# Residual and layer-norm stage of a fused attention and feed-forward kernel: paired statistics, one square root and one reciprocal per trip, with the vector and scalar instruction order rearranged

A Trainium2 kernel in raw Bass, reviewed for correctness before it was run.

## The reference

~~~python
import numpy as np
import jax
import jax.numpy as jnp
def _softmax(x, axis=-1):
    return jax.nn.softmax(x, axis=axis)
def _gelu(x):
    return jax.nn.gelu(x, approximate=True)
def _silu(x):
    return jax.nn.silu(x)
def _sigmoid(x):
    return jax.nn.sigmoid(x)
def _layernorm(x, axis=-1, eps=1e-05):
    m = jnp.mean(x, axis=axis, keepdims=True)
    v = jnp.var(x, axis=axis, keepdims=True)
    return (x - m) / jnp.sqrt(v + eps)
def _scatter_add(tgt, idx, src, axis=0):
    return tgt.at[idx].add(src)
def _segment_sum(src, seg, n):
    return jax.ops.segment_sum(src, seg, n)
kernel_name = 'mk_sandwich_d1_jaxref_r4_e679bc'
def setup_inputs(seed: int=0):
    np.random.seed(seed)
    _w = jnp.asarray
    def _L0_attn_setup():
        import jax, jax.numpy as jnp
        import numpy as np
        HIDDEN = 512
        N_HEADS = 16
        HEAD_DIM = HIDDEN // N_HEADS
        BATCH = 2
        SEQ = 512
        key = jax.random.key(seed)
        ks = jax.random.split(key, 9)
        std = HIDDEN ** (-0.5)
        inp = {'hidden_states': jax.random.normal(ks[0], (BATCH, SEQ, HIDDEN), dtype=jnp.float32), 'q_w': jax.random.normal(ks[1], (HIDDEN, HIDDEN), dtype=jnp.float32) * std, 'k_w': jax.random.normal(ks[2], (HIDDEN, HIDDEN), dtype=jnp.float32) * std, 'v_w': jax.random.normal(ks[3], (HIDDEN, HIDDEN), dtype=jnp.float32) * std, 'o_w': jax.random.normal(ks[4], (HIDDEN, HIDDEN), dtype=jnp.float32) * std, 'q_b': jnp.zeros((HIDDEN,), dtype=jnp.float32), 'k_b': jnp.zeros((HIDDEN,), dtype=jnp.float32), 'v_b': jnp.zeros((HIDDEN,), dtype=jnp.float32), 'o_b': jnp.zeros((HIDDEN,), dtype=jnp.float32)}
        return inp
    _L0_attn_in = _L0_attn_setup()
    def _L0_ffn_setup():
        import jax, jax.numpy as jnp
        import numpy as np
        HIDDEN = 512
        INTER = 2048
        BATCH, LOCAL_SEQ = (2, 1024)
        key = jax.random.key(seed)
        k1, k2, k3 = jax.random.split(key, 3)
        h_shard = jax.random.normal(k1, (BATCH, LOCAL_SEQ, HIDDEN), dtype=jnp.float32)
        w_gate_up = jax.random.normal(k2, (2 * INTER, HIDDEN), dtype=jnp.float32) * 0.02
        w_down = jax.random.normal(k3, (HIDDEN, INTER), dtype=jnp.float32) * 0.02
        return {'h_shard': h_shard, 'w_gate_up': w_gate_up, 'w_down': w_down}
    _L0_ffn_in = _L0_ffn_setup()
    _d = {'L0_attn_hidden_states': _L0_attn_in['hidden_states'], 'L0_attn_q_w': _L0_attn_in['q_w'], 'L0_attn_k_w': _L0_attn_in['k_w'], 'L0_attn_v_w': _L0_attn_in['v_w'], 'L0_attn_o_w': _L0_attn_in['o_w'], 'L0_attn_q_b': _L0_attn_in['q_b'], 'L0_attn_k_b': _L0_attn_in['k_b'], 'L0_attn_v_b': _L0_attn_in['v_b'], 'L0_attn_o_b': _L0_attn_in['o_b'], 'L0_ffn_w_gate_up': _L0_ffn_in['w_gate_up'], 'L0_ffn_w_down': _L0_ffn_in['w_down']}
    _x0 = _d['L0_attn_hidden_states']
    _d['L0_attn_hidden_states'] = jax.random.normal(jax.random.fold_in(jax.random.key(seed), 1), (2, 1024, 512), dtype=_x0.dtype)
    del _x0
    return _d
def reference(L0_attn_hidden_states, L0_attn_q_w, L0_attn_k_w, L0_attn_v_w, L0_attn_o_w, L0_attn_q_b, L0_attn_k_b, L0_attn_v_b, L0_attn_o_b, L0_ffn_w_gate_up, L0_ffn_w_down):
    def _L0_attn_ref(hidden_states, q_w, k_w, v_w, o_w, q_b, k_b, v_b, o_b):
        import jax, jax.numpy as jnp
        import numpy as np
        HIDDEN = 512
        N_HEADS = 16
        HEAD_DIM = HIDDEN // N_HEADS
        BATCH = 2
        SEQ = 512
        b, s, _ = hidden_states.shape
        def proj(w, bias):
            y = hidden_states @ w.T + bias
            return y.reshape(b, s, N_HEADS, HEAD_DIM).transpose(0, 2, 1, 3)
        q = proj(q_w, q_b)
        k = proj(k_w, k_b)
        v = proj(v_w, v_b)
        scale = 1.0 / jnp.sqrt(jnp.float32(HEAD_DIM))
        scores = jnp.einsum('bhqd,bhkd->bhqk', q, k) * scale
        qi = jnp.arange(s)[:, None]
        ki = jnp.arange(s)[None, :]
        scores = jnp.where(ki > qi, -jnp.inf, scores)
        attn = jax.nn.softmax(scores.astype(jnp.float32), axis=-1).astype(q.dtype)
        out = jnp.einsum('bhqk,bhkd->bhqd', attn, v)
        out = out.transpose(0, 2, 1, 3).reshape(b, s, HIDDEN)
        return out @ o_w.T + o_b
    def _L0_ffn_ref(h_shard, w_gate_up, w_down):
        import jax, jax.numpy as jnp
        import numpy as np
        HIDDEN = 512
        INTER = 2048
        BATCH, LOCAL_SEQ = (2, 1024)
        batch, local_seq, hidden = h_shard.shape
        gate_up = jnp.einsum('bsh,oh->bso', h_shard, w_gate_up)
        gate, up = jnp.split(gate_up, 2, axis=-1)
        h = jax.nn.silu(gate) * up
        out = jnp.einsum('bsi,hi->bsh', h, w_down)
        return out
    x = L0_attn_hidden_states
    x = x + _layernorm(_L0_attn_ref(_layernorm(x, axis=-1), L0_attn_q_w, L0_attn_k_w, L0_attn_v_w, L0_attn_o_w, L0_attn_q_b, L0_attn_k_b, L0_attn_v_b, L0_attn_o_b), axis=-1)
    x = x + _layernorm(_L0_ffn_ref(_layernorm(x, axis=-1), L0_ffn_w_gate_up, L0_ffn_w_down), axis=-1)
    return x
_drawn_inputs = setup_inputs
def setup_inputs(seed=0):
    import zlib
    import numpy as np
    out = dict(_drawn_inputs(seed))
    spreads = {'L0_attn_q_b': (0.0, 0.1),
     'L0_attn_k_b': (0.0, 0.1),
     'L0_attn_v_b': (0.0, 0.1),
     'L0_attn_o_b': (0.0, 0.1)}
    factors = {}
    for name, (base, spread) in spreads.items():
        noise = np.random.default_rng([zlib.crc32(name.encode()), seed]).standard_normal(out[name].shape)
        drawn = base * np.exp(spread * noise) if base else spread * noise
        out[name] = jnp.asarray(drawn.astype(out[name].dtype))
    for name, factor in factors.items():
        out[name] = (out[name] * factor).astype(out[name].dtype)
    return out
~~~

## The kernel before

This version passed the check below.

Parts that the change does not touch are left out, as marked.

~~~python
import concourse.bass as bass
from concourse import mybir
from contextlib import ExitStack
import numpy as np
F32 = mybir.dt.float32
F32R = mybir.dt.float32r
BF16 = mybir.dt.bfloat16
ALU = mybir.AluOpType
ACT = mybir.ActivationFunctionType
AX = mybir.AxisListType
P = 128
BATCH, SEQ, HID = 2, 1024, 512
HEADS, HD = 16, 32
INTER = 2048
KT = HID // P
TT = SEQ // P
CH = 512
NCH = SEQ // CH
UNITS = HEADS // 2
QK_ROWS = 3 * HD
ROWS = QK_ROWS + 2
SCALE = float(1.0 / np.sqrt(np.float32(HD)))
MASKED = -1.0e30
EPS = 1e-5
RING = 4
X_SLOTS = 6
DMA = 16
CHUNKS = INTER // P
BLK = 512
BLOCKS = BATCH * SEQ // BLK
BT = BLK // P
GU = 2 * P
STEPS = [(c, kt, max(0, kt * P - c * CH)) for c in range(NCH) for kt in range((c + 1) * CH // P)]
NST = len(STEPS)
CHUNK_END = [max(j for j, s in enumerate(STEPS) if s[0] == c) for c in range(NCH)]
MAXES = [(h, t, 1) for h in range(2) for t in range(TT // 2)] + [(h, t, 2) for h in range(2) for t in range(TT // 2, TT)]
MAX_OFF = [sum(m[2] for m in MAXES[:n]) for n in range(len(MAXES))]
BANKS_MAX = sum(m[2] for m in MAXES)
EARLY = TT
PROJECT_STEP = 6
STAGE_STEP = max(j for j, st in enumerate(STEPS) if st[0] == 0 or st[1] < TT // 2)
DONE = (2, 4, 6, 8, 8, 8, 9, 11, 13, 15, 16, 16)
BEFORE = DONE[PROJECT_STEP]
COPY_STEP = 8
AT_NORM = 4
SPLIT_K = 2
STACK_DMAS = 2 * 6
ALL_UNITS = BATCH * UNITS
LAG_X = 2
AHEAD_X = 6
PROJECT_AFTER = {TT - 1: ((0, 0),), TT: ((0, 1),), 2 * TT - 3: ((1, 0),)}
# ... lines 52 to 61 left out
PER_UNIT = BANKS_MAX + 2 + NCH
OFF_PROJ = MAX_OFF[BEFORE]
AHEAD_V = 3
LAG_T = (2, 3)
FIRST_CHUNKS = (("O", 2), ("O", 5))
MID = [("V", t) for t in range(AHEAD_V)]
END = []
# ... lines 69 to 77 left out
def use_body(g):
    start = len(START) + (PER_UNIT - 2 if g >= 0 else 0)
    return start + max(g, 0) * PER_UNIT + (len(MID) if g >= UNITS else 0) - (2 if g == ALL_UNITS - 1 else 0)
USE_MID = use_body(UNITS - 1) + PER_UNIT
USE_END = use_body(ALL_UNITS - 1)
USES = USE_END + len(END)
def use_max_rows(g):
    return use_body(g) + BANKS_MAX + (2 if 0 <= g < ALL_UNITS - 2 else 0)
def use_of_p(g, c):
    return START.index(("P", (g, c)))
def use_of_xt(e):
    return START.index(("X", e))
def use_of(kind, b, t):
    if kind == "V" and b == 0:
        return START.index(("V", t))
    if kind == "V" or b == 0:
        return USE_MID + MID.index((kind, t))
    return USE_END + END.index((kind, t))
def norm_no(b, t, second):
    n = (2 * TT - 1 if t == TT - 1 else 2 * t + 2) if second else (0 if t == 0 else 2 * t - 1)
    return BATCH * TT + b * 2 * TT + n
NORMS = 3 * BATCH * TT
def at(const, per, i):
    return const if i is None else i * per + const
def build(nc, x, qk_w, v_w, o_w, v_b, o_b, gu_w, dn_w, x1_dram, out):
    ctx = ExitStack()
    with ctx:
        def sb(stack, name, shape, dt=F32):
            return stack.enter_context(nc.sbuf_tensor(name, shape, dt))
        def sem(name):
            return ctx.enter_context(nc.semaphore(name))
        xt_hi = sb(ctx, "xt_hi", [P, BATCH, KT, SEQ], F32R)
        xt_lo = sb(ctx, "xt_lo", [P, BATCH, KT, SEQ], F32R)
        ident = sb(ctx, "ident", [P, P])
        ident_bf = sb(ctx, "ident_bf", [P, P], BF16)
        mask_q = sb(ctx, "mask_q", [P, P], BF16)
        mask_k = sb(ctx, "mask_k", [P, P], BF16)
        ones = sb(ctx, "ones", [P, HD])
        eps = sb(ctx, "eps", [P, 1])
        unused = sb(ctx, "unused", [P, 1])
        stats = sb(ctx, "stats", [P, BT, 6])
        mv = sb(ctx, "mv", [P, BT, 2])
        std = sb(ctx, "std", [P, BT])
        rstd = sb(ctx, "rstd", [P, BT])
        x_in = sb(ctx, "x_in", [P, X_SLOTS, HID])
        start = ExitStack()
# ... lines 124 to 164 left out
        ps = ctx.enter_context(nc.psum_tensor("ps", [P, 8, CH], F32))
        ps_cols = ps.rearrange("p b c -> p (b c)")
        ST_BANK, ACC_BANK = RING, RING + 2
        G_BANK, U_BANK = 4, 6
# ... lines 169 to 222 left out
        def _(sp):
            sp.dma_start(v_bias[:, :], v_b.partition_broadcast(P)).then_inc(consts_loaded, DMA)
            sp.dma_start(o_bias[:, :], o_b.partition_broadcast(P)).then_inc(consts_loaded, DMA)
            def load_x(n):
# ... lines 227 to 229 left out
                elif before >= 2 * TT:
                    sp.wait_ge(x1_ready, before - 2 * TT + 1)
                elif before >= 0:
                    sp.wait_ge(xn_ready, before + 1)
                e = n % (2 * TT)
                src = x1_dram if n >= 4 * TT else x
                sp.dma_start(x_in[:, n % X_SLOTS, :], src[e * P:(e + 1) * P, :]).then_inc(x_loaded[n % X_SLOTS], DMA)
            def load_qk(g, i=None):
                if g >= 2:
                    sp.wait_ge(bank_free, at(use_body(g - 2) - PER_UNIT + 1, 2 * PER_UNIT, i))
                u = g % UNITS
                src = qk_w[u] if i is None else qk_w[bass.ds(i * 2 + u, 1)].rearrange("a p n -> (a p) n")
                sp.dma_start(qk_raw[:, g % 2, :], src).then_inc(qk_loaded[g % 2], DMA)
            def load_stack(g, c, i=None):
                s = g % 2
                cols = slice(c * CH, (c + 1) * CH)
                for h in range(2):
                    q, k = slice(h * HD, (h + 1) * HD), slice((2 + h) * HD, (3 + h) * HD)
                    for stack, rows, part in ((q_stack, q, (st_hi, st_lo, st_hi)), (k_stack, k, (st_hi, st_hi, st_lo))):
                        for n, src in enumerate(part):
                            sp.dma_start(stack[n * HD:(n + 1) * HD, s, h, cols].bitcast(F32), src[rows, c, :].bitcast(F32)).then_inc(stack_loaded[s][c], DMA)
            def body(g, i=None):
                if g + 2 < ALL_UNITS:
# ... lines 253 to 256 left out
                if g + 2 < ALL_UNITS:
                    sp.wait_ge(bank_free, at(use_body(g) + OFF_PROJ + 1, 2 * PER_UNIT, i))
                    load_stack(g + 2, 0, i)
            def residual(b, extra):
                for t in range(X_SLOTS):
                    load_x((2 + b) * TT + t)
                for t in range(TT):
                    e = b * TT + t
                    sp.wait_ge(x1_ready, e + 1)
                    sp.dma_start(x1_dram[e * P:(e + 1) * P, :], x1[:, e % 2, :]).then_inc(x1_stored[e % 2], DMA)
                    if t + X_SLOTS < TT:
                        load_x((2 + b) * TT + t + X_SLOTS)
# ... lines 269 to 278 left out
            sp.wait_ge(vo_split, 1)
            sp.wait_ge(bank_free, use_of_p(0, 0) + 1)
            load_stack(0, 0)
            for n in range(TT + X_SLOTS, 2 * TT):
                load_x(n)
            sp.wait_ge(bank_free, use_of_p(0, 1) + 1)
            load_stack(0, 1)
            sp.wait_ge(vo_split, 2)
            sp.wait_ge(bank_free, use_of_p(1, 0) + 1)
            load_stack(1, 0)
            for b in range(BATCH):
# ... lines 290 to 339 left out
            for s in range(2):
                sp.wait_ge(out_stored[s], DMA * BLOCKS * BT // 2)
        @block.gpsimd
        def _(pool):
# ... lines 344 to 362 left out
            def split(hi, lo, raw, done):
                nc.gpsimd.tensor_copy(hi, raw).then_inc(pool_hi, 1)
                made[0] += 1
                pool.wait_ge(pool_hi, made[0])
                nc.gpsimd.tensor_tensor(lo, raw, hi.bitcast(F32), ALU.subtract).then_inc(done, 1)
            def qk_rest(g, i=None):
                pool.wait_ge(qk_hi_done, at(g + 1, 2, i))
                nc.gpsimd.tensor_tensor(qk_lo[:, g % 2], qk_raw[:, g % 2, 0:KT * P], qk_hi[:, g % 2].bitcast(F32),
                                        ALU.subtract).then_inc(qk_split, 1)
            def pair_values(g, i=None):
                if g >= 2:
# ... lines 374 to 377 left out
            def gu_rest(n, i=None):
                s = n % 2
                pool.wait_ge(gu_hi_done, at(n + 1, 2, i))
                nc.gpsimd.tensor_tensor(gu_lo[:, s], gu_raw[:, s], gu_hi[:, s].bitcast(F32), ALU.subtract).then_inc(gu_split, 1)
            def dn_rest(n, i=None):
                s = n % 2
                pool.wait_ge(dn_hi_done, at(n + 1, 2, i))
                nc.gpsimd.tensor_tensor(dn_lo[:, s], dn_raw[:, s], dn_hi[:, s].bitcast(F32), ALU.subtract).then_inc(dn_split, 1)
            for n, (hi, lo) in enumerate(((vw_hi, vw_lo), (ow_hi, ow_lo))):
                pool.wait_ge(vo_hi_done, n + 1)
                nc.gpsimd.tensor_tensor(lo[:, :, :], vo_raw[:, n], hi[:, :, :].bitcast(F32), ALU.subtract).then_inc(vo_split, 1)
                if n == 0:
                    qk_rest(0)
                    qk_rest(1)
            for b in range(BATCH):
                g0 = b * UNITS
                if b == 0:
                    pool.wait_ge(bank_free, use_of("V", b, TT - 1) + 1)
                    pair_values(g0)
                with pool.Fori(0, UNITS // 2 - 1) as i:
# ... lines 398 to 411 left out
                for t in range(TT):
                    e = b * TT + t
                    n = 2 * TT + e
                    pool.wait_ge(x_loaded[n % X_SLOTS], DMA * (n // X_SLOTS + 1))
                    pool.wait_ge(y_ready, e + 1)
                    if e >= 2:
                        pool.wait_ge(x1_stored[e % 2], DMA * (e // 2))
                        pool.wait_ge(xn_ready, 2 * TT + e - 1)
                    nc.gpsimd.tensor_tensor(x1[:, e % 2, :], x_in[:, n % X_SLOTS, :], y[:, e % 2, :], ALU.add).then_inc(x1_ready, 1)
                    if b + 1 < BATCH and t == TT - 2:
                        pool.wait_ge(bank_free, use_of("V", b + 1, TT - 1) + 1)
                        pair_values(g0 + UNITS)
                    if b + 1 == BATCH and t == 2:
                        gu_rest(1)
                    if b + 1 == BATCH and t == 5:
                        dn_rest(0)
            with pool.Fori(0, BLOCKS * CHUNKS // 2 - 1) as i:
                for s in range(2):
                    gu_rest(s + 2, i)
                    dn_rest(s + 1, i)
            dn_rest(BLOCKS * CHUNKS - 1)
        @block.scalar
        def _(act):
            def root(n, slot, tiles=1):
                act.wait_ge(var_ready, n + 1 if tiles == 1 else NORMS + tiles * (n + 1 - NORMS))
                nc.scalar.activation(std[:, slot:slot + tiles], mv[:, slot:slot + tiles, 1], ACT.Sqrt, bias=eps[:, :]).then_inc(std_ready, 1)
            def hi_of_xt(b, t, use):
                act.wait_ge(bank_full, use + 1)
                nc.scalar.activation(xt_hi[:, b, :, t * P:(t + 1) * P], ps[:, use % RING].rearrange("p (k c) -> p k c", k=KT),
                                     ACT.Copy).then_inc(xt_hi_ready, 1)
            def hi_of_proj(g, c, use, i=None):
                if use is None:
                    act.wait_ge(late_full, at(g, 2, i))
                else:
                    act.wait_ge(bank_full, at(use + 1, 2 * PER_UNIT, i))
                bank = ACC_BANK if use is None else use % RING
                if g >= 1:
                    act.wait_ge(stack_loaded[(g - 1) % 2][c], at(DMA * STACK_DMAS * ((g - 1) // 2 + 1), DMA * STACK_DMAS, i))
                nc.scalar.activation(st_hi[:, c, :], ps[:, bank], ACT.Identity, bias=qk_raw[:, g % 2, KT * P:]).then_inc(st_hi_ready, 1)
            def hi_of_vo(n, hi):
                act.wait_ge(vo_loaded[n], DMA)
                nc.scalar.activation(hi[:, :, :], vo_raw[:, n], ACT.Copy).then_inc(vo_hi_done, 1)
            def hi_of_qk(g, i=None):
                s = g % 2
                act.wait_ge(qk_loaded[s], at(DMA * (g // 2 + 1), DMA, i))
                nc.scalar.activation(qk_hi[:, s].rearrange("p k n -> p (k n)"), qk_raw[:, s, 0:KT * P], ACT.Copy).then_inc(qk_hi_done, 1)
            def exps(g, j, i=None):
                c, kt, off = STEPS[j]
                for h in range(2):
                    act.wait_ge(score_full, at(2 * NST * g + 2 * j + h + 1, 4 * NST, i))
                    if g * NST + j >= 2 and h == 0:
                        act.wait_ge(p_used, at(NST * g + j - 1, 2 * NST, i))
                    nc.scalar.activation(probs[:, j % 2, h, 0:CH - off], ps[:, ST_BANK + h, 0:CH - off], ACT.Exp,
                                         scale=SCALE).then_inc(p_ready, 1)
            def copy_acc(g, c, i=None):
                act.wait_ge(p_used, at(NST * g + CHUNK_END[c] + 1, 2 * NST, i))
                if g and c == 0:
                    act.wait_ge(normalised, at(NCH * g, 2 * NCH, i))
                rows = slice(c * 2 * HD, (c + 1) * 2 * HD)
                nc.scalar.activation(outs[rows, :], ps[0:2 * HD, ACC_BANK + c], ACT.Copy).then_inc(acc_read, 1)
                nc.scalar.activation(sums[rows, :], ps[2 * HD:4 * HD, ACC_BANK + c], ACT.Copy).then_inc(acc_read, 1)
            def hi_of_attn(b, c):
                g = (b + 1) * UNITS - 1
                act.wait_ge(late_full, g)
                act.wait_ge(normalised, NCH * g + c + 1)
                cols = slice(c * CH, (c + 1) * CH)
                nc.scalar.activation(xt_hi[:, b, KT - 1, cols], attn[:, KT - 1, cols], ACT.Copy).then_inc(attn_hi_ready, 1)
            def max_rows(g, use, i=None):
                for c in range(NCH):
                    act.wait_ge(bank_full, at(use + c + 1, 2 * PER_UNIT, i))
                    nc.scalar.activation(q_stack[QK_ROWS:ROWS, g % 2, 0, c * CH:(c + 1) * CH], ps[0:2, (use + c) % RING], ACT.Copy).then_inc(m_rows0, 1)
            def body(g, i=None):
                use = use_body(g)
                projected = g + 2 < ALL_UNITS
                for j in range(NST if g >= 0 else 0):
                    exps(g, j, i)
                    if projected and j == 1:
                        hi_of_qk(g + 2, i)
                    if projected and j == STAGE_STEP:
                        hi_of_proj(g + 2, 0, use + OFF_PROJ, i)
                    if j == (COPY_STEP if g < ALL_UNITS - 1 else CHUNK_END[0] + 2):
                        copy_acc(g, 0, i)
                    if g == ALL_UNITS - 1 and j == NST - 2:
                        hi_of_attn(g // UNITS, 0)
                if g >= 0:
                    copy_acc(g, 1, i)
                if g + 1 < ALL_UNITS:
                    max_rows(g + 1, use_max_rows(g), i)
                if projected:
                    hi_of_proj(g + 2, 1, None, i)
            def residual(b, extra):
                lag = LAG_T[b]
                for t in range(TT + lag):
                    if t < TT:
                        root(norm_no(b, t, False), 0)
                    if 1 <= t <= TT:
                        root(norm_no(b, t - 1, True), 1)
                    if t >= lag:
                        hi_of_xt(b, t - lag, use_of("T", b, t - lag))
                    extra(t)
            act.wait_ge(consts_loaded, 2 * DMA)
            act.wait_ge(consts_made, 1)
            for e in range(2 * TT + LAG_X):
                if e < 2 * TT:
                    root(e, e % 2)
                if e >= LAG_X:
                    d = e - LAG_X
                    hi_of_xt(d // TT, d % TT, use_of_xt(d))
                    for g, c in PROJECT_AFTER.get(d, ()):
                        hi_of_proj(g, c, use_of_p(g, c))
                if e == 3:
                    hi_of_vo(0, vw_hi)
                elif e in (4, 5):
                    hi_of_qk(e - 4)
                elif e == 6:
                    hi_of_vo(1, ow_hi)
            body(-1)
            def hi_of_gu(n, i=None):
                s = n % 2
                act.wait_ge(gu_loaded[s], at(DMA * (n // 2 + 1), DMA, i))
                if n >= 2:
                    act.wait_ge(gu_full, at(2 * n - 2, 4, i))
                nc.scalar.activation(gu_hi[:, s], gu_raw[:, s], ACT.Copy).then_inc(gu_hi_done, 1)
            def hi_of_dn(n, i=None):
                s = n % 2
                act.wait_ge(dn_loaded[s], at(DMA * (n // 2 + 1), DMA, i))
                if n >= 2:
                    act.wait_ge(down_done, at(n - 1, 2, i))
                nc.scalar.activation(dn_hi[:, s], dn_raw[:, s], ACT.Copy).then_inc(dn_hi_done, 1)
            def silus(n, i=None):
                s = n % 2
                act.wait_ge(gu_full, at(2 * n + 1, 4, i))
                if n >= 2:
                    act.wait_ge(h_ready, at(n - 1, 2, i))
                nc.scalar.activation(silu[:, s, :], ps[:, G_BANK + s], ACT.Silu).then_inc(silu_ready, 1)
            def first_chunks(t):
# ... lines 548 to 553 left out
            for b in range(BATCH):
                g0 = b * UNITS
                for s in range(2) if b else ():
                    act.wait_ge(x1_stored[s], DMA * b * TT // 2)
                nc.scalar.activation(unused[:, :], eps[:, :], ACT.Exp)
                with act.Fori(0, UNITS // 2 - 1) as i:
                    for s in range(2):
                        body(g0 + s, i)
                body(g0 + UNITS - 2)
                body(g0 + UNITS - 1)
                for c in range(NCH - 1 if b + 1 == BATCH else 0, NCH):
                    hi_of_attn(b, c)
                if b + 1 == BATCH:
                    hi_of_gu(0)
                residual(b, first_chunks if b + 1 == BATCH else lambda t: None)
            def chunk(n, i=None):
                if n >= 2:
                    silus(n, i)
                if n < BLOCKS * CHUNKS - 2:
                    hi_of_gu(n + 2, i)
                if n < BLOCKS * CHUNKS - 1:
                    hi_of_dn(n + 1, i)
            for blk in range(BLOCKS):
                n0 = blk * CHUNKS
                chunk(n0)
                if blk:
                    root(NORMS + blk - 1, 0, BT)
                chunk(n0 + 1)
                with act.Fori(0, CHUNKS // 2 - 2) as i:
                    chunk(n0 + 2, i)
                    chunk(n0 + 3, i)
                chunk(n0 + CHUNKS - 2)
                chunk(n0 + CHUNKS - 1)
            root(NORMS + BLOCKS - 1, 0, BT)
        @block.vector
        def _(vec):
            n_dve = [0]
            def step(ins):
                n_dve[0] += 1
                ins.then_inc(dve, 1)
                vec.wait_ge(dve, n_dve[0])
            def moments(src, slot):
                step(nc.vector.bn_stats(stats[:, slot, :], src))
                nc.vector.bn_aggr(mv[:, slot, :], stats[:, slot, :]).then_inc(var_ready, 1)
            def normed(dst, src, n, slot):
                vec.wait_ge(std_ready, n + 1)
                step(nc.vector.reciprocal(rstd[:, slot:slot + 1], std[:, slot:slot + 1]))
                return nc.vector.tensor_scalar(dst, src, mv[:, slot, 0:1], rstd[:, slot:slot + 1], ALU.subtract, ALU.mult)
            tiles_lo = [0]
            def lo_of_xt(b, t, use):
                tiles_lo[0] += 1
                vec.wait_ge(xt_hi_ready, tiles_lo[0])
                cols = slice(t * P, (t + 1) * P)
                nc.vector.tensor_tensor(xt_lo[:, b, :, cols], ps[:, use % RING].rearrange("p (k c) -> p k c", k=KT),
                                        xt_hi[:, b, :, cols].bitcast(F32), ALU.subtract).then_inc(bank_free, 1)
            def lo_of_proj(g, c, use, i=None, banks=2):
                vec.wait_ge(st_hi_ready, at(NCH * g + c + 1, 2 * NCH, i))
                bank, free = (ACC_BANK, late_free) if use is None else (use % RING, bank_free)
                nc.vector.scalar_tensor_tensor(st_lo[:, c, :], ps[:, bank], qk_raw[:, g % 2, KT * P:], st_hi[:, c, :].bitcast(F32),
                                               ALU.add, ALU.subtract).then_inc(free, banks)
            def values(b, t):
                use = use_of("V", b, t)
                vec.wait_ge(bank_full, use + 1)
                if b and t == 0:
                    vec.wait_ge(v_paired, b * UNITS)
                nc.vector.tensor_tensor(v[:, t, :], ps[:, use % RING], v_bias[:, :], ALU.add).then_inc(bank_free, 1)
            def maxima(tiles, use, i=None):
                for n in tiles:
                    h, t, banks = MAXES[n]
                    first = use + MAX_OFF[n]
                    vec.wait_ge(bank_full, at(first + banks, 2 * PER_UNIT, i))
                    scores = ps_cols[:, first % RING * CH:first % RING * CH + (t + 1) * P]
                    nc.vector.reduce_max(m_full[:, t, h:h + 1], scores, AX.X).then_inc(bank_free, banks)
            def negated(g, use, i=None):
                vec.wait_ge(bank_free, at(use, 2 * PER_UNIT, i))
                nc.vector.tensor_scalar(m_cols[:, :, 0:2, 0], m_full[:, :, :], -1.0, None, ALU.mult).then_inc(dve_unit, 1)
                vec.wait_ge(dve_unit, at(g + 1, 2, i))
                nc.vector.scalar_tensor_tensor(m_cols[:, :, 0:2, 1], m_full[:, :, :], -1.0, m_cols[:, :, 0:2, 0].bitcast(F32),
                                               ALU.mult, ALU.subtract).then_inc(m_ready, 1)
            def max_rows(g, use, i=None):
                for c in range(NCH):
                    vec.wait_ge(bank_full, at(use + c + 1, 2 * PER_UNIT, i))
                    vec.wait_ge(m_rows0, at(NCH * g + c + 1, 2 * NCH, i))
                    nc.vector.tensor_copy(q_stack[QK_ROWS:ROWS, g % 2, 1, c * CH:(c + 1) * CH], ps[HD:HD + 2, (use + c) % RING]).then_inc(bank_free, 1)
            def normalise(g, i=None):
                vec.wait_ge(acc_read, at(2 * NCH * (g + 1), 4 * NCH, i))
                nc.vector.reciprocal(sums[:, :], sums[:, :]).then_inc(inverted, 1)
                vec.wait_ge(inverted, at(g + 1, 2, i))
                rows = slice((g % 2) * 2 * HD, (g % 2 + 1) * 2 * HD)
                k = g % UNITS // 2
                for c in range(NCH):
                    part = slice(c * 2 * HD, (c + 1) * 2 * HD)
                    dst = attn[rows, k, c * CH:(c + 1) * CH] if i is None else \
                        attn[rows, bass.ds(i + k, 1), c * CH:(c + 1) * CH].rearrange("p a c -> p (a c)")
                    nc.vector.tensor_tensor(dst, outs[part, :], sums[part, :], ALU.mult).then_inc(normalised, 1)
            def normalise_last(g, c):
                vec.wait_ge(acc_read, 2 * (NCH * g + c + 1))
                part, cols = slice(c * 2 * HD, (c + 1) * 2 * HD), slice(c * CH, (c + 1) * CH)
                step(nc.vector.reciprocal(sums[part, :], sums[part, :]))
                nc.vector.tensor_tensor(attn[(g % 2) * 2 * HD:(g % 2 + 1) * 2 * HD, KT - 1, cols], outs[part, :], sums[part, :], ALU.mult).then_inc(normalised, 1)
            def lo_of_attn(b, c):
                vec.wait_ge(attn_hi_ready, NCH * b + c + 1)
                cols = slice(c * CH, (c + 1) * CH)
                nc.vector.tensor_tensor(xt_lo[:, b, KT - 1, cols], attn[:, KT - 1, cols], xt_hi[:, b, KT - 1, cols].bitcast(F32),
                                        ALU.subtract).then_inc(attn_last_split, 1)
            def body(g, i=None, before=True):
                use = use_body(g)
                projected = g + 2 < ALL_UNITS
# ... lines 662 to 667 left out
                late = use_max_rows(g) - BANKS_MAX
                maxima(range(BEFORE, len(MAXES)), late, i)
                negated(g + 1, use_max_rows(g), i)
                max_rows(g + 1, use_max_rows(g), i)
                if projected:
                    lo_of_proj(g + 2, 1, None, i, banks=1)
            def hidden(n, i=None):
                s = n % 2
                vec.wait_ge(silu_ready, at(n + 1, 2, i))
                vec.wait_ge(gu_full, at(2 * n + 2, 4, i))
                nc.vector.tensor_tensor(h32[:, s, :], ps[:, U_BANK + s], silu[:, s, :], ALU.mult).then_inc(h_part, 1)
                vec.wait_ge(h_part, at(2 * n + 1, 4, i))
                if n >= 2:
                    vec.wait_ge(down_done, at(n - 1, 2, i))
                nc.vector.tensor_copy(h_hi[:, s, :], h32[:, s, :]).then_inc(h_part, 1)
                vec.wait_ge(h_part, at(2 * n + 2, 4, i))
                nc.vector.tensor_tensor(h_lo[:, s, :], h32[:, s, :], h_hi[:, s, :].bitcast(F32), ALU.subtract).then_inc(h_ready, 1)
            def residual(b):
                lag = LAG_T[b]
                for t in range(AHEAD_V if b + 1 < BATCH else 0):
                    values(b + 1, t)
                for t in range(TT + lag):
                    if t < TT:
                        use, e = use_of("O", b, t), b * TT + t
                        vec.wait_ge(bank_full, use + 1)
                        nc.vector.tensor_tensor(y[:, e % 2, :], ps[:, use % RING], o_bias[:, :], ALU.add).then_inc(bank_free, 1)
                        if b + 1 < BATCH and t + AHEAD_V < TT:
                            values(b + 1, t + AHEAD_V)
                        vec.wait_ge(bank_free, use + 1)
                        moments(y[:, e % 2, :], 0)
                    if 1 <= t <= TT:
                        e1 = b * TT + t - 1
                        vec.wait_ge(x1_ready, e1 + 1)
                        moments(x1[:, e1 % 2, :], 1)
                    if t < TT:
                        normed(y[:, e % 2, :], y[:, e % 2, :], norm_no(b, t, False), 0).then_inc(y_ready, 1)
                    if t >= lag:
                        lo_of_xt(b, t - lag, use_of("T", b, t - lag))
                    if 1 <= t <= TT:
                        normed(xn[:, e1 % 2, :], x1[:, e1 % 2, :], norm_no(b, t - 1, True), 1).then_inc(xn_ready, 1)
                    if b + 1 == BATCH and TT <= t < TT + 2:
                        hidden(t - TT)
            vec.wait_ge(consts_loaded, 2 * DMA)
            n = 0
            for e in range(2 * TT + LAG_X):
                if e < 2 * TT:
                    vec.wait_ge(x_loaded[e % X_SLOTS], DMA * (e // X_SLOTS + 1))
                    moments(x_in[:, e % X_SLOTS, :], e % 2)
                if 1 <= e <= 2 * TT:
                    d = e - 1
                    normed(xn[:, d % 2, :], x_in[:, d % X_SLOTS, :], d, d % 2).then_inc(xn_ready, 1)
                while e >= LAG_X and n < len(START):
                    kind, t = START[n]
                    n += 1
                    if kind == "X":
                        lo_of_xt(t // TT, t % TT, use_of_xt(t))
                        if t < 2 * TT - 1:
                            break
                    if kind == "V":
                        values(0, t)
                    if kind == "P":
                        lo_of_proj(*t, use_of_p(*t), banks=1 + t[0])
            body(-1, before=False)
            for b in range(BATCH):
                g0 = b * UNITS
# ... lines 733 to 741 left out
                if b + 1 < BATCH:
                    normalise(g0 + UNITS - 1)
                else:
                    normalise(ALL_UNITS - 2)
                for c in range(NCH):
                    if b + 1 == BATCH:
                        normalise_last(ALL_UNITS - 1, c)
                    lo_of_attn(b, c)
                residual(b)
            def finish(blk):
                final = blk + 1 == BLOCKS
                if not final:
                    vec.wait_ge(down_done, CHUNKS * (blk + 1))
                    for t in range(BT):
                        nc.vector.tensor_copy(acc[:, t, :], ps[:, t]).then_inc(acc_out, 1)
                    vec.wait_ge(acc_out, BT * (blk + 1))
                src = ps if final else acc
                for t in range(BT):
                    if final:
                        vec.wait_ge(out_full, t + 1)
                    step(nc.vector.bn_stats(stats[:, t, :], src[:, t, :]))
                    nc.vector.bn_aggr(mv[:, t, :], stats[:, t, :]).then_inc(var_ready, 1)
                vec.wait_ge(std_ready, NORMS + blk + 1)
                step(nc.vector.reciprocal(rstd[:, :], std[:, :]))
                for t in range(BT):
                    e = blk * BT + t
                    ex = 2 * BATCH * TT + e
                    step(nc.vector.tensor_scalar(acc[:, t, :], src[:, t, :], mv[:, t, 0:1], rstd[:, t:t + 1], ALU.subtract, ALU.mult))
                    vec.wait_ge(x_loaded[ex % X_SLOTS], DMA * (ex // X_SLOTS + 1))
                    if e >= 2:
                        vec.wait_ge(out_stored[e % 2], DMA * (e // 2))
                    nc.vector.tensor_tensor(out_t[:, e % 2, :], x_in[:, ex % X_SLOTS, :], acc[:, t, :], ALU.add).then_inc(out_ready, 1)
            for blk in range(BLOCKS):
                if blk:
                    hidden(blk * CHUNKS)
                    finish(blk - 1)
                    hidden(blk * CHUNKS + 1)
                with vec.Fori(0, CHUNKS // 2 - 1) as i:
                    hidden(blk * CHUNKS + 2, i)
                    hidden(blk * CHUNKS + 3, i)
            finish(BLOCKS - 1)
        @block.tensor
        def _(pe):
            def three(dst, hi, lo, r_hi, r_lo, start, stop):
                nc.tensor.matmul(dst, hi, r_hi, start=start, stop=False)
                nc.tensor.matmul(dst, hi, r_lo, start=False, stop=False)
                return nc.tensor.matmul(dst, lo, r_hi, start=False, stop=stop)
            def ring(use, i=None):
                if use >= RING:
                    pe.wait_ge(bank_free, at(use - RING + 1, 2 * PER_UNIT, i))
                return ps[:, use % RING]
            def transpose_x(n, use):
                pe.wait_ge(xn_ready, n + 1)
                bank = ring(use)
                for k in range(KT):
# ... lines 797 to 820 left out
            def first_pass(g, n, use, i=None):
                s = g % 2
                if n in (0, EARLY):
                    pe.wait_ge(stack_loaded[s][0 if n == 0 else 1], at(DMA * STACK_DMAS * (g // 2 + 1), DMA * STACK_DMAS, i))
                h, t, banks = MAXES[n]
                ring(use + banks - 1, i)
# ... lines 827 to 843 left out
            def scores(g, j, i=None):
                s = g % 2
                c, kt, off = STEPS[j]
                if kt == 0:
                    pe.wait_ge(bank_free, at(use_body(g) - NCH + c + 1, 2 * PER_UNIT, i))
                diagonal = kt * P >= c * CH
                n = 2 * (NST * g + j)
# ... lines 851 to 913 left out
            def gate_and_up(blk, n, i=None):
# ... lines 915 to 919 left out
                for part, bank in enumerate((G_BANK, U_BANK)):
# ... lines 921 to 923 left out
                    last.then_inc(gu_full, 1)
            def down(blk, n, first, final, i=None):
                s = n % 2
                pe.wait_ge(h_ready, at(n + 1, 2, i))
                pe.wait_ge(dn_split, at(n + 1, 2, i))
                for t in range(BT):
                    if first and blk:
                        pe.wait_ge(acc_out, BT * (blk - 1) + t + 1)
                    cols = slice(t * P, (t + 1) * P)
                    last = three(ps[:, t], h_hi[:, s, cols], h_lo[:, s, cols], dn_hi[:, s], dn_lo[:, s], first, final)
# ... lines 934 to 942 left out
            for kind, t in START:
                if kind == "X":
                    transpose_x(t, use_of_xt(t))
                elif kind == "V":
                    if t == 0:
                        pe.wait_ge(vo_split, 1)
                    pe.wait_ge(bank_free, use_of_xt(t) + 1)
                    tokens_by_weights(0, t, vw_hi, vw_lo, use_of("V", 0, t))
                elif kind == "P":
                    pe.wait_ge(bank_free, use_of_xt(TT - 1) + 1)
                    project(t[0], 0, t[1], use_of_p(*t), banks=1 + t[0])
            pe.wait_ge(consts_made, 2)
            body(-1)
            pe.wait_ge(vo_split, 2)
            for b in range(BATCH):
# ... lines 958 to 965 left out
                else:
                    residual(b, END, first_chunks)
            pe.wait_ge(bank_free, USES)
            for blk in range(BLOCKS):
                n0 = blk * CHUNKS
# ... lines 971 to 980 left out
def kernel(**inputs):
# ... lines 982 to 1003 left out
    args = [nc.dram_tensor(k, v.shape, _mybir.dt.from_np(v.dtype), kind="ExternalInput").ap() for k, v in arrays.items()]
    x1 = nc.dram_tensor("x1_dram", (BATCH * SEQ, HID), _mybir.dt.float32, kind="Internal").ap()
    out = nc.dram_tensor("out", (BATCH * SEQ, HID), _mybir.dt.float32, kind="ExternalOutput").ap()
# ... lines 1007 to 1010 left out
~~~

## The change

Each trip of the residual stage normalises the attention output of tile t and the new residual stream of tile t-1. The change lets the two norms share one Sqrt on the scalar engine and one reciprocal on the vector engine, by gathering both statistics in slots 0 and 1 before the root is taken. The transposed-tile evacuation moves to the front of the trip, the two `bn_stats` are issued back to back so that their latencies overlap, and the first two hidden chunks move one trip later. The counts on `var_ready` and `std_ready` are rewritten to follow, with `ROOTS` as the new base for the final norms.

~~~diff
--- before.py
+++ after.py
@@ -92,12 +92,10 @@
         return START.index(("V", t))
     if kind == "V" or b == 0:
         return USE_MID + MID.index((kind, t))
     return USE_END + END.index((kind, t))
-def norm_no(b, t, second):
-    n = (2 * TT - 1 if t == TT - 1 else 2 * t + 2) if second else (0 if t == 0 else 2 * t - 1)
-    return BATCH * TT + b * 2 * TT + n
 NORMS = 3 * BATCH * TT
+ROOTS = 2 * TT + BATCH * (TT + 1)
 def at(const, per, i):
     return const if i is None else i * per + const
 def build(nc, x, qk_w, v_w, o_w, v_b, o_b, gu_w, dn_w, x1_dram, out):
     ctx = ExitStack()
@@ -431,10 +429,10 @@
                     dn_rest(s + 1, i)
             dn_rest(BLOCKS * CHUNKS - 1)
         @block.scalar
         def _(act):
-            def root(n, slot, tiles=1):
-                act.wait_ge(var_ready, n + 1 if tiles == 1 else NORMS + tiles * (n + 1 - NORMS))
+            def root(norms, slot, tiles=1):
+                act.wait_ge(var_ready, norms)
                 nc.scalar.activation(std[:, slot:slot + tiles], mv[:, slot:slot + tiles, 1], ACT.Sqrt, bias=eps[:, :]).then_inc(std_ready, 1)
             def hi_of_xt(b, t, use):
                 act.wait_ge(bank_full, use + 1)
                 nc.scalar.activation(xt_hi[:, b, :, t * P:(t + 1) * P], ps[:, use % RING].rearrange("p (k c) -> p k c", k=KT),
@@ -501,20 +499,19 @@
                     hi_of_proj(g + 2, 1, None, i)
             def residual(b, extra):
                 lag = LAG_T[b]
                 for t in range(TT + lag):
-                    if t < TT:
-                        root(norm_no(b, t, False), 0)
-                    if 1 <= t <= TT:
-                        root(norm_no(b, t - 1, True), 1)
                     if t >= lag:
                         hi_of_xt(b, t - lag, use_of("T", b, t - lag))
+                    if t <= TT:
+                        slots = range(0 if t < TT else 1, 2 if t else 1)
+                        root((2 + 2 * b) * TT + min(2 * t + 1, 2 * TT), slots[0], len(slots))
                     extra(t)
             act.wait_ge(consts_loaded, 2 * DMA)
             act.wait_ge(consts_made, 1)
             for e in range(2 * TT + LAG_X):
                 if e < 2 * TT:
-                    root(e, e % 2)
+                    root(e + 1, e % 2)
                 if e >= LAG_X:
                     d = e - LAG_X
                     hi_of_xt(d // TT, d % TT, use_of_xt(d))
                     for g, c in PROJECT_AFTER.get(d, ()):
@@ -576,16 +573,16 @@
             for blk in range(BLOCKS):
                 n0 = blk * CHUNKS
                 chunk(n0)
                 if blk:
-                    root(NORMS + blk - 1, 0, BT)
+                    root(NORMS + BT * blk, 0, BT)
                 chunk(n0 + 1)
                 with act.Fori(0, CHUNKS // 2 - 2) as i:
                     chunk(n0 + 2, i)
                     chunk(n0 + 3, i)
                 chunk(n0 + CHUNKS - 2)
                 chunk(n0 + CHUNKS - 1)
-            root(NORMS + BLOCKS - 1, 0, BT)
+            root(NORMS + BT * BLOCKS, 0, BT)
         @block.vector
         def _(vec):
             n_dve = [0]
             def step(ins):
@@ -594,12 +591,14 @@
                 vec.wait_ge(dve, n_dve[0])
             def moments(src, slot):
                 step(nc.vector.bn_stats(stats[:, slot, :], src))
                 nc.vector.bn_aggr(mv[:, slot, :], stats[:, slot, :]).then_inc(var_ready, 1)
+            def centred(dst, src, slot):
+                return nc.vector.tensor_scalar(dst, src, mv[:, slot, 0:1], rstd[:, slot:slot + 1], ALU.subtract, ALU.mult)
             def normed(dst, src, n, slot):
                 vec.wait_ge(std_ready, n + 1)
                 step(nc.vector.reciprocal(rstd[:, slot:slot + 1], std[:, slot:slot + 1]))
-                return nc.vector.tensor_scalar(dst, src, mv[:, slot, 0:1], rstd[:, slot:slot + 1], ALU.subtract, ALU.mult)
+                return centred(dst, src, slot)
             tiles_lo = [0]
             def lo_of_xt(b, t, use):
                 tiles_lo[0] += 1
                 vec.wait_ge(xt_hi_ready, tiles_lo[0])
@@ -686,28 +685,43 @@
                 lag = LAG_T[b]
                 for t in range(AHEAD_V if b + 1 < BATCH else 0):
                     values(b + 1, t)
                 for t in range(TT + lag):
-                    if t < TT:
-                        use, e = use_of("O", b, t), b * TT + t
+                    e, e1 = b * TT + t, b * TT + t - 1
+                    first, second = t < TT, 1 <= t <= TT
+                    if first:
+                        use = use_of("O", b, t)
                         vec.wait_ge(bank_full, use + 1)
                         nc.vector.tensor_tensor(y[:, e % 2, :], ps[:, use % RING], o_bias[:, :], ALU.add).then_inc(bank_free, 1)
                         if b + 1 < BATCH and t + AHEAD_V < TT:
                             values(b + 1, t + AHEAD_V)
-                        vec.wait_ge(bank_free, use + 1)
-                        moments(y[:, e % 2, :], 0)
-                    if 1 <= t <= TT:
-                        e1 = b * TT + t - 1
-                        vec.wait_ge(x1_ready, e1 + 1)
-                        moments(x1[:, e1 % 2, :], 1)
-                    if t < TT:
-                        normed(y[:, e % 2, :], y[:, e % 2, :], norm_no(b, t, False), 0).then_inc(y_ready, 1)
                     if t >= lag:
                         lo_of_xt(b, t - lag, use_of("T", b, t - lag))
-                    if 1 <= t <= TT:
-                        normed(xn[:, e1 % 2, :], x1[:, e1 % 2, :], norm_no(b, t - 1, True), 1).then_inc(xn_ready, 1)
-                    if b + 1 == BATCH and TT <= t < TT + 2:
-                        hidden(t - TT)
+                    if second:
+                        vec.wait_ge(x1_ready, e1 + 1)
+                        nc.vector.bn_stats(stats[:, 1, :], x1[:, e1 % 2, :]).then_inc(dve, 1)
+                        n_dve[0] += 1
+                        second_stats = n_dve[0]
+                    if first:
+                        vec.wait_ge(bank_free, use + 1)
+                        nc.vector.bn_stats(stats[:, 0, :], y[:, e % 2, :]).then_inc(dve, 1)
+                        n_dve[0] += 1
+                    if second:
+                        vec.wait_ge(dve, second_stats)
+                        nc.vector.bn_aggr(mv[:, 1, :], stats[:, 1, :]).then_inc(var_ready, 1)
+                    if first:
+                        vec.wait_ge(dve, n_dve[0])
+                        nc.vector.bn_aggr(mv[:, 0, :], stats[:, 0, :]).then_inc(var_ready, 1)
+                    if t <= TT:
+                        slots = slice(0 if first else 1, 2 if second else 1)
+                        vec.wait_ge(std_ready, 2 * TT + b * (TT + 1) + t + 1)
+                        step(nc.vector.reciprocal(rstd[:, slots], std[:, slots]))
+                    if first:
+                        centred(y[:, e % 2, :], y[:, e % 2, :], 0).then_inc(y_ready, 1)
+                    if second:
+                        centred(xn[:, e1 % 2, :], x1[:, e1 % 2, :], 1).then_inc(xn_ready, 1)
+                    if b + 1 == BATCH and t > TT:
+                        hidden(t - TT - 1)
             vec.wait_ge(consts_loaded, 2 * DMA)
             n = 0
             for e in range(2 * TT + LAG_X):
                 if e < 2 * TT:
@@ -760,9 +774,9 @@
                     if final:
                         vec.wait_ge(out_full, t + 1)
                     step(nc.vector.bn_stats(stats[:, t, :], src[:, t, :]))
                     nc.vector.bn_aggr(mv[:, t, :], stats[:, t, :]).then_inc(var_ready, 1)
-                vec.wait_ge(std_ready, NORMS + blk + 1)
+                vec.wait_ge(std_ready, ROOTS + blk + 1)
                 step(nc.vector.reciprocal(rstd[:, :], std[:, :]))
                 for t in range(BT):
                     e = blk * BT + t
                     ex = 2 * BATCH * TT + e
~~~

## The check

The check is the build for the chip, then a run in the instruction-level simulator with its race detector on. The run must end, and the outputs must be finite and agree with the reference within bounds. The ways it can end:

A. it passes
B. a data race: two accesses to the same memory (SBUF, PSUM or DRAM) that nothing orders, a PSUM bank conflict among them
C. a semaphore race: a wait that different increments can meet, or an increment or clear that is not ordered with a wait and can change what the wait sees
D. deadlock or hang: instructions wait on each other for ever, whether the build finds the cycle, the simulator stops, or the run times out
E. NaN or inf turns up in an output or on the way
F. wrong values: finite, but they differ from the reference by more than the check allows
G. a read of memory that was never written or still holds another tile's data, or an access out of bounds
H. the build refuses the kernel: no space, an operand or instruction that the hardware rules do not allow, or a check of the builder such as low-precision accumulation
I. the chip stops the program with an error

## The review, before the run

Constants: TT=8, BATCH=2, BT=4, NORMS=48, ROOTS=16+2·9=34.

**var_ready.** The prologue gives 16. In residual `b`, trip 0 adds 1, trips 1 to 7 add 2 each and trip 8 adds 1. The total after trip t is (2+2b)·8 + min(2t+1, 16), exactly what `root(...)` waits for. Batch 1 ends at 48 = NORMS. The final roots wait for `NORMS + BT * blk`, the same numbers as the old formula.

**std_ready.** There are 16 prologue roots (`root(e + 1, e % 2)` waits for the same value as before), then nine per batch. Vector waits for `2 * TT + b * (TT + 1) + t + 1`: 17..25, then 26..34. `finish` starts at 35. These match.

**Slots.** Trip 0 uses slot 0, trips 1 to 7 use 0:2, and trip 8 uses slot 1. `range` on scalar and `slice` on vector agree. No unwritten `std` or `mv` column is read.

**dve.** Two `bn_stats` are in flight when `vec.wait_ge(dve, second_stats)` is reached. Both increments come from the in-order vector queue, so the lower count means the first has finished. The old code already relied on this, waiting for `bank_free` at `use + 1` after `values` had issued a later increment. `n_dve` is bumped by hand for both, so later `step` calls stay aligned.

**mv, std, rstd, stats.**
- Scalar reads `mv` after `var_ready`.
- Vector overwrites `mv` only a trip later, after `std_ready`.
- `reciprocal` is stepped before either `centred` reads `rstd`.
- `centred` sees both aggregates through `std_ready`.
- The next trip's writes of `mv` and `rstd` follow dve waits on instructions issued after both `centred` reads.

**y, x1, xn.**
- Writing `y` for e needs Pool finished with e-2. Vector waited for `x1_ready` ≥ e-1 on the previous trip.
- `x1` is still guarded on Pool by `x1_stored` and `xn_ready`.
- `xn` of tile t-1 overwrites tile t-3. `lo_of_xt(t-lag)` precedes it, and with lag 2 or 3 this proves that transpose finished.

**Ring order.** Vector still frees O(t), then V(t+3), then T(t-lag), so cumulative `bank_free` still matches use numbers. The `y` add is awaited by `use + 1` before `bn_stats` reads it.

**Deadlock, the doubtful area.**
- `y_ready(t)` now also depends on T(t-lag). That transpose needs `xn(t-lag)`, finished on trip t-lag+1 ≤ t-1, and ring banks freed no later than the previous trip.
- Scalar now does `hi_of_xt` before `root`, and vector does `lo_of_xt` before its statistics, so the orders agree.
- In batch 1, Pool blocks in `gu_rest(1)` after x1(2). The scalar `extra` that feeds it can be no later than trip 3, or the old version would have hung; its root needs y(3), x1(2) and the transposed tile T(0).
- The same argument closes `dn_rest(0)` after x1(5), with scalar trip 6.
- T(2) follows the gate chunk after O5, which needs `gu_rest(1)` but nothing from trip 5.

**hidden.** With lag 3, chunks 0 and 1 now run on trips 9 and 10, still in order. Scalar waits on neither while the residual lasts. `hidden(1)` now follows the last `lo_of_xt`, so PE's `wait_ge(bank_free, USES)` no longer implies that it has read bank 7.

The next gate chunk on that bank therefore needs another wait ahead of it. `gate_and_up`'s opening lines are not shown. It takes a loop index, and bank reuse must be guarded on every later chunk, so a generic wait for n ≥ 2 is very likely. This deserves the least trust.

**Operands and numerics.** `mv[:, 0:2, 1]` is the strided form already used with BT tiles. The two-column reciprocal is ordinary. The arithmetic is unchanged.

Chances: A 88%, B 4%, C 1%, D 4%, E 0.5%, F 1.5%, G 0.5%, H 0.5%, I 0%.

Forecast: A

## The result

The version passed the check.

## An earlier try

An earlier version of this change deadlocked:

~~~text
DeadlockException: Deadlock detected!
simulate(): machine quiescent with 29 timeline(s) still parked — deadlock:
  core 0 I-1587: parked on SemWait { wait: SyncWait { sync_type: semaphore, id: 143, ant_name: Some("var_ready"), wait_mode: sem_ge_imm, wait_value: Some(21), wait_reg: None }, receive_overhead_ns: 8 }
  core 0 I-1589: parked on DeviceAcquire { device: Engine { engine: Activation, component: WAIT_STAGE }, role: OTHER, parts: DeviceParts { mask: 65535, mode: 0 } }
  core 0 I-1591: parked on DeviceAcquire { device: Engine { engine: Activation, component: WAIT_STAGE }, role: OTHER, parts: DeviceParts { mask: 65535, mode: 0 } }
  core 0 I-1593: parked on DeviceAcquire { device: Engine { engine: Activation, component: WAIT_STAGE }, role: OTHER, parts: DeviceParts { mask: 65535, mode: 0 } }
  core 0 I-1595: parked on DeviceAcquire { device: Engine { engine: Activation, component: WAIT_STAGE }, role: OTHER, parts: DeviceParts { mask: 65535, mode: 0 } }
  core 0 I-1597: parked on DeviceAcquire { device: Engine { engine: Activation, component: WAIT_STAGE }, role: OTHER, parts: DeviceParts { mask: 65535, mode: 0 } }
[cut]
~~~

From that version to this one:

~~~diff
--- before.py
+++ after.py
@@ -494,23 +494,23 @@
                 if g >= 0:
                     copy_acc(g, 1, i)
                 if g + 1 < ALL_UNITS:
                     max_rows(g + 1, use_max_rows(g), i)
                 if projected:
                     hi_of_proj(g + 2, 1, None, i)
             def residual(b, extra):
                 lag = LAG_T[b]
                 for t in range(TT + lag):
+                    if t >= lag:
+                        hi_of_xt(b, t - lag, use_of("T", b, t - lag))
                     if t <= TT:
                         slots = range(0 if t < TT else 1, 2 if t else 1)
                         root((2 + 2 * b) * TT + min(2 * t + 1, 2 * TT), slots[0], len(slots))
-                    if t >= lag:
-                        hi_of_xt(b, t - lag, use_of("T", b, t - lag))
                     extra(t)
             act.wait_ge(consts_loaded, 2 * DMA)
             act.wait_ge(consts_made, 1)
             for e in range(2 * TT + LAG_X):
                 if e < 2 * TT:
                     root(e + 1, e % 2)
                 if e >= LAG_X:
                     d = e - LAG_X
                     hi_of_xt(d // TT, d % TT, use_of_xt(d))
~~~

## Why

The earlier try decides the main point. Its vector code was the same as in the final version. The only difference shown is on scalar, which took the root before `hi_of_xt(b, t - lag, use_of("T", b, t - lag))`. It stopped with scalar parked on `var_ready` at 21. In batch 0, `root((2 + 2 * b) * TT + min(2 * t + 1, 2 * TT), slots[0], len(slots))` asks for 16 + 5 = 21 at t = 2. With `LAG_T = (2, 3)`, that is the first trip with a transposed tile to evacuate.

Code order in that trip was:
- Scalar: the root (waits for 21), then `hi_of_xt`.
- Vector: the `y` add, `values`, `lo_of_xt` (waits for `xt_hi_ready`), then the two `bn_aggr` that raise `var_ready`.

The prologue and trips 0 and 1 give 16 + 1 + 2 = 19. The two missing increments stand behind vector's `lo_of_xt`. That waits for the `hi_of_xt` that stands behind scalar's root. Each holds what the other needs. The printed text shows the scalar side; vector's wait is not among the printed lines and follows from the code.

The final version puts `hi_of_xt` first on scalar, so both engines take the transposed tile before the statistics. Of vector's norms the tile needs `xn` of tile t-lag, which vector finishes on trip t-lag+1, at latest t-1; its transpose also waits for a free ring bank. The version before the change also agreed, the other way round: roots before `hi_of_xt`, and both moments before `lo_of_xt`.

Counts hold:
- `var_ready` after trip t of batch b is (2+2b)·8 + min(2t+1, 16). Trip 8 adds only one increment. Without the `min`, batch 0 would wait there for 33 with 32 given, while vector waits for that root (not run).
- `std_ready` gets 16 prologue roots and nine per batch, so `ROOTS` is 34. The four final roots end at 38. Keeping `NORMS + blk + 1` would ask for 49 and hang (not run).

Shared slots hold:
- In trips 1 to 7 vector aggregates slot 1 before slot 0. The root waits for 2t+1 on top of the base, so it covers both. One fewer would let it read slot 0 of `mv` early (not run).
- `step(nc.vector.reciprocal(rstd[:, slots], std[:, slots]))` is awaited before either `centred`. Scalar's next write of `std` waits for aggregates issued after it.
- `vec.wait_ge(dve, second_stats)` names the earlier of two pending increments. Both come from one in-order queue.
- `xn` of tile t-1 overwrites tile t-3. In batch 1 the lag is 3, so this trip's `lo_of_xt` proves that tile has been transposed. The wait on `std_ready` proves it too, because scalar's root now stands behind `hi_of_xt` of the same tile, which waits for that transpose.

Not settled: the guard that lets the gate chunk reuse bank 7. `hidden(1)` now runs on trip 10, after the last `lo_of_xt`, so `pe.wait_ge(bank_free, USES)` no longer covers its read. The opening lines of `gate_and_up` are left out. The pass shows that the race detector found no unordered access, not which line orders it.

## On a chip

No chip run is shown, so the Sqrt table's real error is untested there; the Trainium skill's page "ScalarE: Activation LUTs" calls the sqrt budget loose and advises measuring it. The same skill's page "VectorE: DVE Perf Modes" reports stale same-engine reads when no semaphore stands between writer and reader; the code does wait on `dve` between each `bn_stats` and its `bn_aggr`, and after the `reciprocal`. Whether sharing the root saves time is shown by nothing here.

## The review in hindsight

The forecast was right, and the deciding step was "Scalar now does `hi_of_xt` before `root`, and vector does `lo_of_xt` before its statistics, so the orders agree." The earlier try confirms it: with the scalar order reversed and vector unchanged, the run deadlocked at `var_ready` 21. The counts, 34 for `ROOTS` and nine roots per batch, were worked out with numbers and stand.

Two steps were weaker than they look. "T(2) follows the gate chunk after O5" is stated as fact. `FIRST_CHUNKS` and the order in which vector frees the banks point to it, but the lines that fill `END` and place the chunk on the tensor engine are left out. The bank 7 guard was argued from likelihood, and the review said so openly.

It named bank 7 as the place of least trust. The margin that an actual run proved thin was the scalar and vector order within a trip. The review closed that in one line, without counting what a reversed order would do on trip 2 of batch 0.

## What to carry to other kernels

When work moves earlier in one engine's trip, write both engines' orders side by side for the first trip in which every conditional part is active, and check that no wait's producer stands, on the other engine, behind a wait that later work of the waiting engine must meet. Here one engine's order alone decided between a deadlock and a pass. When several increments are merged into one, recount every later wait on that semaphore, with the shorter first and last trips included.
